# A change to a kernel

A Trainium2 kernel in raw Bass. Each change is traced through the code before it is run; then its result is given, and at the end why.

## The inputs

From the reference program:

~~~python
kernel_name = 'mk_gnn_preln_d2_gnn_r8_fe1c5e'
~~~

The reference program's inputs, by name, type and shape:

~~~text
x: float32 [6250, 128]
src: int32 [206250]
dst: int32 [206250]
edge_attr_128: float32 [206250, 128]
L0_gnn_W: float32 [128, 128]
L0_gnn_b: float32 [128]
L0_gnn_gamma: float32 [128]
L0_gnn_beta: float32 [128]
L1_gnn_u: float32 [64, 128]
L1_gnn_W1: float32 [384, 128]
L1_gnn_b1: float32 [128]
L1_gnn_W2: float32 [128, 128]
L1_gnn_b2: float32 [128]
L1_gnn_W3: float32 [128, 128]
L1_gnn_b3: float32 [128]
~~~

## The kernel

This version passes the check below. Parts that the changes do not touch are left out, as marked.

~~~python
# ... lines 1 to 3 stand in the diff
F32 = mybir.dt.float32
F32R = mybir.dt.float32r
BF16 = mybir.dt.bfloat16
F16 = mybir.dt.float16
I32 = mybir.dt.int32
I16 = mybir.dt.int16
ALU = mybir.AluOpType
ACT = mybir.ActivationFunctionType
AX = mybir.AxisListType
P = 128
GT = 5
GE = GT * P
CG = 4
CT = CG * GT
W = 32
WT = 6
CP = CT * WT
WC = 96
R = 3
QUAD = 4
EPS = 1e-5
NOWHERE = 20000.0
DB = 9
def gnn_kernel(nc, x, src, dst, edge_attr, w_gcn, b_gcn, gamma, beta, u, w1, b1, w2, b2, w3, b3, out):
    N, D = x.shape
    E = src.shape[0]
    NC = 512
    BC = NC // P
    NB = -(-N // P)
# ... lines 33 to 35 left out
    S = -(-E // (R * CT * P))
    STEPS = S + 1
    GLESS = (0, 1, 15)
    GN = STEPS - len(GLESS)
    GB = S * CG
    CC = R * S
    FULL = E // GE
    AW = N + WC
    KEYS = NB * WT
    DN = 2 * STEPS
# ... lines 46 to 56 left out
    with ExitStack() as ctx:
        def sb(name, shape, dt=F32, scope=ctx):
            return scope.enter_context(nc.sbuf_tensor(name, shape, dt))
        def bank(name, shape, scope):
# ... lines 61 to 65 left out
            def link(ins):
                count[0] += 1
                ins.then_inc(steps, 1)
                v.wait_ge(steps, count[0])
            return link
        dinv = sb("dinv", [P, NB])
        acc = sb("acc", [P, 2, AW])
# ... lines 73 to 81 left out
        dense_now = sb("dense_now", [CP, DN])
# ... lines 83 to 85 left out
        span_int = sb("span_int", [1, 2], I32)
        iota_c = sb("iota_c", [P, WC])
        iota_w = sb("iota_w", [P, W])
        ident = sb("ident", [P, P])
# ... lines 90 to 95 stand in the diff
            v.tensor_tensor(shift[:], m0, m1, ALU.subtract)
            link(v.tensor_tensor(rstd[:], s0, s1, ALU.add))
            v.tensor_scalar(mean[:], mean[:], 0.5, None, ALU.mult)
            link(v.scalar_tensor_tensor(out=shift[:], in0=shift[:], scalar=0.25, in1=shift[:],
                                        op0=ALU.mult, op1=ALU.mult))
            v.scalar_tensor_tensor(out=var[:], in0=rstd[:], scalar=1.0 / P, in1=shift[:],
                                   op0=ALU.mult, op1=ALU.add).then_inc(var_ready, 1)
# ... lines 103 to 106 left out
            v.scalar_tensor_tensor(out=shift[:], in0=mean[:], scalar=-1.0, in1=rstd[:],
                                   op0=ALU.mult, op1=ALU.mult).then_inc(norm_ready, 1)
        iota_key = sb("iota_key", [P, KEYS, 2], F16)
        iota_lo = iota_key[:, 0:P, :]
# ... lines 111 to 116 stand in the diff
        HOTS = 4
        drel_last = sb("drel_last", [P, GB, GT], I16, degree)
        iota_deg = sb("iota_deg", [P, WT, CT], I16, degree)
        iota_node = sb("iota_node", [CP, P, S], F16, degree)
# ... lines 121 to 126 left out
        hot = [sb(f"deg_hot{k}", [P, DB, WT, CT], BF16, degree) for k in range(HOTS)]
        low_hot = [sb(f"low_hot{k}", [CP, P, S], F16, degree) for k in range(R)]
        block_hot = sb("block_hot", [CP, R, NB, S], F16, degree)
        hot_ready, counted, low_made, placed_deg, deg_step = (
            sem(f"deg_{n}", degree) for n in "hot counted low_made placed step".split())
# ... lines 132 to 155 left out
        def weigh_blocks(v, r):
            whole = [CP, NB, S]
            v.tensor_tensor(block_hot[:, r], block_hot[:, r], tally[:, r * S:(r + 1) * S].unsqueeze(1)
                            .to_broadcast(whole), ALU.mult).then_inc(low_made, 1)
# ... lines 160 to 178 left out
        with ExitStack() as scope:
# ... lines 180 to 233 left out
            with nc.Block() as block:
# ... lines 235 to 329 left out
                def _(v):
# ... lines 331 to 399 left out
                    for k, first in enumerate(GLESS):
                        last = (GLESS + (STEPS,))[k + 1]
# ... lines 402 to 417 left out
                    v.scalar_tensor_tensor(out=dense_node[:, 2 * S:DN], in0=ps_x[0:CP, 3 * CC + 2 * S:3 * CC + DN],
                                           scalar=-float(WT), in1=start_all[0:CP, 1, GN:S],
                                           op0=ALU.add, op1=ALU.subtract)
                    low_nodes(v, link)
# ... lines 422 to 427 stand in the diff
                    make_low(v, 1)
                    make_hot(v, 5)
# ... lines 430 to 448 left out
                def _(act):
                    def save_turn(k):
                        act.wait_ge(turned, k + 1)
                        first = 0
                        rows = turn[k % 2] if k < 2 * R else ps_rows_t
                        if R <= k < 2 * R:
                            act.copy(rel[:, k - R], rows[:, 0:GT, 0:GB]).then_inc(turn_read, 1)
# ... lines 456 to 461 left out
                        else:
# ... lines 463 to 465 left out
                            part = slice(c * GB * GT, min((c + 1) * GB, DN * CG) * GT)
# ... lines 467 to 496 left out
                def _(pe):
                    def turn_rows(k):
# ... lines 499 to 502 left out
                        if k < R:
                            rows, by_edge = drow[:, k, :], False
                        elif k < 2 * R:
                            rows, by_edge = grow[:, k - R, :], True
                        elif k == 2 * R:
                            rows, by_edge = raw_d[:, 1, :].bitcast(F32), True
# ... lines 509 to 529 left out
                    def find_slots():
# ... lines 531 to 543 left out
                        for k in range(R):
                            first, last = (0, S) if k < 2 else (GN, S)
# ... lines 546 to 590 left out
        with ExitStack() as scope:
            ps_tally = bank("ps_tally", [P, 512], scope)
            ps_degree = bank("ps_degree", [P, 512], scope)
            with nc.If(passes > 1):
                with nc.Fori(1, passes):
                    with nc.Block() as block:
                        @block.vector
                        def _(v):
# ... lines 599 to 602 left out
                    with nc.Block() as block:
                        @block.vector
                        def _(v):
# ... lines 606 to 615 left out
                            v.tensor_tensor(dinv[:], dinv[:], ps_degree[:, 0:NB], ALU.add)
                        @block.tensor
                        def _(pe):
                            for b in range(BATCHES):
# ... lines 620 to 626 stand in the diff
            scaled = sb("scaled", [P, ROWS, NC], scope=scope)
            ps_rows = [bank(f"ps_rows{k}", [P, BC, P], scope) for k in range(ROWS)]
            ps_self = [bank(f"ps_self{k}", [P, NC], scope) for k in range(2)]
# ... lines 630 to 634 left out
            with nc.Block() as block:
                @block.gpsimd
                def _(pool):
                    pool.wait_ge(affine, 1)
                    for c in range(CHUNKS):
# ... lines 640 to 642 left out
                        pool.tensor_scalar(scaled[:, c % ROWS, 0:n], h_t[:, c * NC:c * NC + n], bn[:, 4:5], bn[:, 6:7],
                                           ALU.mult, ALU.add).then_inc(scaled_ok, 1)
                    pool.memset(acc[:, 0, NB * P:], 0.0)
                @block.tensor
                def _(pe):
# ... lines 648 to 666 left out
                def _(act):
                    act.activation(dinv[:], dinv[:], ACT.Sqrt, bias=1.0).then_inc(deg_root, 1)
                    def save_self(c):
                        n = width(c) * P
                        act.wait_ge(self_turned, c + 1)
                        act.copy(h_t[:, c * NC:c * NC + n], ps_self[c % 2][:, 0:n]).then_inc(self_saved, 1)
# ... lines 673 to 681 left out
                def _(v):
# ... lines 683 to 687 left out
                    v.tensor_tensor(bn[:, 6:7], BETA, bn[:, 5:6], ALU.subtract).then_inc(affine, 1)
                    v.wait_ge(deg_root, 1)
                    v.reciprocal(dinv[:], dinv[:]).then_inc(dinv_ok, 1)
                    v.wait_ge(dinv_ok, 1)
                    def low_part(c):
# ... lines 693 to 699 stand in the diff
                        if c >= ROWS:
                            v.wait_ge(row_out[c % ROWS], 16 * (c // ROWS))
# ... lines 702 to 711 left out
                def _(sp):
# ... lines 713 to 719 left out
        ATTRS = 8
        GATHERS = GT
# ... lines 722 to 728 stand in the diff
        FEWER_SUMS = {p: [(what, t) for what, t in pieces if what < 2] for p, pieces in SUMS.items()}
        def gathers(s):
            return 0 <= s < STEPS and s not in GLESS
        def gathered_before(s):
            return sum(gathers(k) for k in range(s))
        def chunk_of(s, j):
            if j == 2:
                return 1, gathered_before(s)
# ... lines 737 to 770 stand in the diff
            gather_in = [sem(f"gather_in{k}", scope) for k in range(GATHERS)]
            rows_saved = sem("rows_saved", scope)
            last_in = sem("last_in", scope)
            with nc.Fori(0, passes):
                with nc.Block() as block:
                    @block.vector
                    def _(v):
                        v.sem_clear(pass_step)
# ... lines 779 to 792 left out
                with nc.Fori(0, chunk_passes):
                    with nc.Block() as block:
                        @block.sync
                        def _(sp):
                            for s in (summed, rows_used, last_in, *attr_in):
# ... lines 798 to 804 stand in the diff
                            pool.dma_reset()
                            for s in (attr_hots, rows_hots, sums_saved, rows_saved, place_hots, placed, added, *gather_in):
                                pool.sem_clear(s)
                        @block.vector
                        def _(v):
                            v.sem_clear(pass_step)
# ... lines 811 to 815 left out
                    with nc.Block() as block:
                        @block.sync
                        def _(sp):
                            for a in range(CC):
                                r, c = chunk_of(*ATTR[a])
                                if a >= 2:
                                    sp.wait_ge(summed, a - 1)
# ... lines 823 to 825 left out
                                for g in range(groups, CG):
                                    sp.dma_start(attr[:, held + g, :], attr_last).then_inc(last_in, 16)
# ... lines 828 to 833 left out
                        def _(pool):
                            for s in range(GN):
                                for t in range(GT):
# ... lines 837 to 839 left out
                                    for g in range(CG):
                                        pool.indirect_dma_start(
                                            gathered[:, n % GATHERS, g, :], None, table,
                                            bass.IndirectOffsetOnAxis(ap=index[:, s * CG + g, t:t + 1], axis=0),
# ... lines 844 to 864 stand in the diff
                                    act.wait_ge(placed, attr_place(a - 1) + 1)
                                act.copy(sums_sb[:, 1, :], ps_sums[:, 1, 0:P]).then_inc(sums_saved, 1)
                            def save_rows(s):
                                k = gathered_before(s)
                                act.wait_ge(rows_used, GT * (k + 1))
                                if k >= 1:
                                    before = max(t for t in range(s) if gathers(t))
                                    act.wait_ge(placed, PLACE_NO["rows", before] + 1)
# ... lines 873 to 897 stand in the diff
                                if n >= 2:
                                    v.wait_ge(built, QUAD * (n - 1))
                                d, b = divmod(n, QUADS)
                                first = column_of(d) * CT + b * QUAD
# ... lines 902 to 908 left out
                                v.tensor_tensor(key_hot[:, n % 2],
# ... lines 910 to 912 left out
                                 .then_inc(hots, 1)
# ... lines 914 to 919 left out
                            def make_attr_hot(s, j):
                                if s + j >= 1:
                                    v.wait_ge(summed, ATTR_NO[s - 1 + j, 1 - j] + 1)
                                make_hot(attr_hot, *chunk_of(s, j)).then_inc(attr_hots, 1)
                            def make_rows_hot(s):
                                k = gathered_before(s)
                                if k >= 1:
                                    before = max(t for t in range(s) if gathers(t))
                                    v.wait_ge(summed, ATTR_NO[before, 2] + 1)
                                    v.wait_ge(rows_used, GT * k)
                                make_hot(rows_hot, 1, k).then_inc(rows_hots, 1)
                            def make_place(n, nodes):
                                if n >= 2:
                                    v.wait_ge(placed, n - 1)
# ... lines 934 to 946 stand in the diff
                            def add(what, s, r, first, last):
                                n = PLACE_NO[what, s]
# ... lines 949 to 961 stand in the diff
                                for b in range(2 * QUADS):
# ... lines 963 to 1019 stand in the diff
                                        pe.wait_ge(rows_hots, k + 1)
                                    else:
                                        pe.wait_ge(attr_hots, s * 2 + j + 1)
                                    if not (first and j == 0):
                                        pe.wait_ge(sums_saved, a)
                                    pe.wait_ge(attr_in[held], loads)
                                hot = rows_hot if j == 2 else attr_hot
# ... lines 1027 to 1030 left out
                                if t == GT - 1:
                                    ins.then_inc(summed, 1)
                            def sum_rows(k, t, first):
# ... lines 1034 to 1037 left out
                                pe.wait_ge(gather_in[t], k * (16 * CG) + 16 * CG)
                                for g in range(CG):
# ... lines 1040 to 1091 stand in the diff
                                            loads = i * 48 - (like + odd) * 24 + 16 * (a_like // 2 + 1)
# ... lines 1093 to 1110 stand in the diff
                                last = s
                                while gathers(s - 1) and gathers(s) and s % 2 and last + 2 <= STEPS\
                                        and gathers(last) and gathers(last + 1):
                                    last += 2
                                if last > s + 2:
                                    with pe.Fori((s + 1) // 2, (last + 1) // 2) as i:
                                        step(i, 1, s)
                                        step(i, 0, s + 1)
                                    s = last
# ... lines 1120 to 1135 stand in the diff
            xs = sb("xs2", [P, NB, P], scope=scope)
            stats = sb("stats2", [P, NB, 6], scope=scope)
            mean, var, rstd, shift = (sb(n, [P, NB], scope=scope) for n in ("mean2", "var2", "rstd2", "shift2"))
            w1_sb = sb("w1_sb", [P, 3, P], scope=scope)
            w2_sb, w3_sb = (sb(n, [P, P], scope=scope) for n in ("w2_sb", "w3_sb"))
            w_in, b1u_done = sem("mlp_w_in", scope), sem("mlp_b1u_done", scope)
            relu_ring, h2_ring, h2t_ring, z1_ring, z2_ring, y_ring = (
                ring(n) for n in ("relu_ring", "h2_ring", "h2t_ring", "z1_ring", "z2_ring", "y_ring"))
            ps_turn, ps_1, ps_2, ps_3 = ([bank(f"ps_{n}{k}", [P, NC], scope) for k in range(2)]
# ... lines 1145 to 1161 left out
            with nc.Block() as block:
                @block.sync
                def _(sp):
                    sp.dma_start(w1_sb[:], w1.rearrange("(k p) n -> p k n", p=P)).then_inc(w_in, 16)
                    sp.dma_start(w2_sb[:], w2).then_inc(w_in, 16)
                    sp.dma_start(w3_sb[:], w3).then_inc(w_in, 16)
# ... lines 1168 to 1171 left out
                    sp.dma_start(xs[0:TAILN, FB, :], x[FB * P:N, :]).then_inc(x_in[CHUNKS - 1], 16)
                    sp.dma_start(b3_rows[:], b3.rearrange("(a n) -> a n", a=1).to_broadcast([P, P]))\
                      .then_inc(b3_in, 16)
                    for c in range(CHUNKS):
                        sp.wait_ge(y_ready, c + 1)
                        rows_of = y_ring[:, c % 2, :].rearrange("p (b f) -> p b f", b=BC)
                        if c < CHUNKS - 1:
                            sp.dma_start(out_full[:, c * BC:(c + 1) * BC, :], rows_of).then_inc(y_out[c % 2], 16)
                        else:
                            sp.dma_start(out[FB * P:N, :], rows_of[0:TAILN, 0, :]).then_inc(y_out[c % 2], 16)
# ... lines 1182 to 1184 left out
                def _(pool):
# ... lines 1186 to 1197 left out
                def _(v):
                    link = chained(v, dve_step)
                    def add_conv(c):
                        v.wait_ge(x_in[c], 16)
                        v.wait_ge(relu_ready, c + 1)
                        for b in range(c * BC, c * BC + width(c)):
                            part = slice((b - c * BC) * P, (b - c * BC + 1) * P)
# ... lines 1205 to 1241 left out
                def _(act):
                    for c in range(CHUNKS):
# ... lines 1244 to 1250 left out
                        act.copy(acc[:, 1, c * NC:c * NC + n], ps_2[c % 2][:, 0:n]).then_inc(agg_saved, 1)
# ... lines 1252 to 1278 left out
                def _(pe):
                    for c in range(CHUNKS):
                        if c >= 2:
# ... lines 1282 to 1289 stand in the diff
                            pe.matmul(ps_3[0][:, 0:1], w1_sb[:, 2, :], U, start=True, stop=True).then_inc(b1u_done, 1)
                        n = width(c) * P
# ... lines 1292 to 1297 left out
                    for s in range(CHUNKS + M3_AT):
                        if s < CHUNKS:
# ... lines 1300 to 1302 left out
                            for k in range(width(s)):
                                part = slice(k * P, (k + 1) * P)
# ... lines 1305 to 1321 left out
                        if s >= M3_AT:
# ... lines 1323 to 1326 left out
                            for k in range(width(c)):
                                part = slice(k * P, (k + 1) * P)
# ... lines 1329 to 1352 left out
~~~

## The check

Each version is built for the chip and then run in the instruction-level simulator with its race detector on. The run must end, and the outputs must be finite and agree with the reference within bounds. A version can fail by a data race, a semaphore race, a deadlock, NaN or inf, wrong values, a read of memory that it has not written, or a refusal by the build. The simulator fills memory that was never written with NaN and refuses most reads of bytes that still belong to an earlier tile. The race detector takes semaphore waits and drains, with what follows from them, as order. Queue order serves between TensorE's matmuls and transposes, except in the row-tile case below; on another engine it does not order a compute instruction's write after an earlier compute instruction's read, whatever the distance. It also counts as data races, when nothing orders them, two engines on one PSUM bank and 32-partition quadrant, reads included; two matmuls from different row tiles of one tiling mode into one bank and quadrant; and two Pool instructions in which different Q7 cores both read or both write the same 16 partitions, the cores being counted from each operand's start partition. A wait on an engine's compute instruction covers its earlier compute instructions. Most reads of SBUF or PSUM bytes last written under another tensor's name are refused, padding included.

## Change 1, to the kernel above

~~~diff
--- before.py
+++ after.py
@@ -1,3 +1,4 @@
+import math
 from contextlib import ExitStack
 import concourse.bass as bass
 from concourse import mybir
@@ -90,6 +91,8 @@
         cols = sb("cols", [P, 8])
         B_GCN, GAMMA, BETA, B1, B2, U, b1u, eps_col = (cols[:, k:k + 1] for k in range(8))
         bn = sb("bn", [P, 8])
+        size = sb("size", [P, 3])
+        unscale = sb("unscale", [P, P])
         def layer_norm_stats(v, link, stats, mean, var, rstd, shift, var_ready, root_ready, norm_ready, meanwhile=None):
             m0, m1, s0, s1 = stats[:, :, 1], stats[:, :, 4], stats[:, :, 2], stats[:, :, 5]
             v.tensor_tensor(mean[:], m0, m1, ALU.add)
@@ -111,6 +114,18 @@
         BLOCKS = (0, 2, 1)
         def flat(tile):
             return tile[:].rearrange("p g t -> p (g t)")
+        def find_scale(v, link):
+            v.scalar_tensor_tensor(out=size[:, 0:1], in0=GAMMA, scalar=-1.0, in1=GAMMA, op0=ALU.mult, op1=ALU.max)
+            link(v.scalar_tensor_tensor(out=size[:, 1:2], in0=BETA, scalar=-1.0, in1=BETA, op0=ALU.mult, op1=ALU.max))
+            link(v.scalar_tensor_tensor(out=size[:, 0:1], in0=size[:, 0:1], scalar=math.sqrt(N) * 1.01,
+                                        in1=size[:, 1:2], op0=ALU.mult, op1=ALU.add))
+            link(v.tensor_scalar(size[:, 0:1], size[:, 0:1], 1e-25, None, ALU.max))
+            link(v.tensor_single_scalar(size[:, 0:1].bitcast(I32), size[:, 0:1].bitcast(I32), 0x7f800000, ALU.bitwise_and))
+            link(v.tensor_scalar(size[:, 1:2], size[:, 0:1], 2.0 ** -14, None, ALU.mult))
+            link(v.reciprocal(size[:, 2:3], size[:, 1:2]))
+            v.tensor_tensor(GAMMA, GAMMA, size[:, 2:3], ALU.mult)
+            v.tensor_tensor(BETA, BETA, size[:, 2:3], ALU.mult)
+            v.tensor_scalar(unscale[:], ident[:], size[:, 1:2], None, ALU.mult)
         h_t = acc[:, 0, 0:NB * P]
         xs = acc[:, 1, 0:NB * P].rearrange("p (b f) -> p b f", f=P)
         degree = ExitStack()
@@ -422,6 +437,8 @@
                     def bn_part(c):
                         v.wait_ge(lin_saved, c + 1)
                         return v.bn_stats(bstats[:, c, :], h_t[:, c * NC:min(N, (c + 1) * NC)])
+                    v.wait_ge(w_in, 16 * W_LOADS)
+                    find_scale(v, link)
                     make_low(v, 0)
                     make_hot(v, 4)
                     bn_part(0)
@@ -620,7 +637,7 @@
                                 count(pe, b, ps_tally)
                             place_degrees(pe, ps_degree)
         degree.close()
-        table_sb = sb("table_sb", [P, NB, 2, P], F32R)
+        table_sb = sb("table_sb", [P, NB, 2, P], F16)
         ROWS = 3
         with ExitStack() as scope:
             row_ring = sb("row_ring", [P, ROWS, BC, P], scope=scope)
@@ -693,7 +710,7 @@
                         n = width(c)
                         v.wait_ge(high_ready, c + 1)
                         v.tensor_tensor(table_sb[:, c * BC:c * BC + n, 1, :], row_ring[:, c % ROWS, 0:n, :],
-                                        table_sb[:, c * BC:c * BC + n, 0, :].bitcast(F32), ALU.subtract)\
+                                        table_sb[:, c * BC:c * BC + n, 0, :], ALU.subtract)\
                          .then_inc(low_ready, 1)
                     for c in range(CHUNKS):
                         n = width(c)
@@ -722,7 +739,10 @@
         QUADS = CT // QUAD
         PAIRS = CT // 2
         LAG = 2
-        PART = [range(NB * j // CT, NB * (j + 1) // CT) for j in range(CT)]
+        SLOTS = 2 * CP
+        TILES = 2 * CT
+        WIN = 2 * P
+        PART = [range(2 * NB * j // TILES, 2 * NB * (j + 1) // TILES) for j in range(TILES)]
         SUMS = {1: [(0, 0), (0, 1)], 3: [(0, 2), (0, 3)], 5: [(0, 4), (3, 0)], 7: [(3, 1)], 8: [(1, 0), (1, 1)],
                 10: [(1, 2), (1, 3)], 12: [(1, 4), (3, 2)], 14: [(2, 0), (2, 1)], 16: [(2, 2), (2, 3)],
                 18: [(2, 4), (3, 3)], 19: [(3, 4)]}
@@ -737,34 +757,33 @@
             return (2 * j, s) if s < S else (1, GN + j)
         ATTR = [(s, j) for s in range(STEPS) for j in range(3 if gathers(s) else 2)]
         ATTR_NO = {what: a for a, what in enumerate(ATTR)}
-        PLACES = [(what, t) for s in range(STEPS + 1) for what, t in (
-                      ("rows", s - 1), ("dense0", s - 1), ("attr0", s), ("attr1", s), ("dense1", s - 1))
+        PLACES = [(what, t) for s in range(STEPS + 2) for what, t in (
+                      ("rows", s - 1), ("dense0", s - 2), ("attr0", s), ("attr1", s), ("dense1", s - 2))
                   if 0 <= t < STEPS and (what != "rows" or gathers(t))]
         PLACE_NO = {what: n for n, what in enumerate(PLACES)}
-        def place_bank(n):
-            what, s = PLACES[n]
-            return int(what == "attr1" or what == "dense1" and s < STEPS - 1)
+        def place_bank(what, s):
+            return (s + (what == "rows")) % 2
         def attr_place(a):
             s, j = ATTR[a]
             return PLACE_NO["rows" if j == 2 else f"attr{j}", s]
         with ExitStack() as scope:
-            counts_sb = [sb(f"counts_sb{k}", [P, NB, CP], F32R, scope) for k in range(2)]
+            counts_sb = [sb(f"counts_sb{k}", [P, NB, SLOTS], F16, scope) for k in range(2)]
             lo_hot = sb("lo_hot", [P, 2, 2, P, 2], BF16, scope)
             key_hot = sb("key_hot", [P, 2, 2, KEYS, 2], BF16, scope)
             attr_hot = sb("attr_hot", [P, GT, CG, W], scope=scope)
             rows_hot = sb("rows_hot", [P, GT, CG, W], scope=scope)
             place_hot = sb("place_hot", [P, 2, WC], scope=scope)
-            product = sb("product", [CP, P], scope=scope)
-            product_low = sb("product_low", [CP, P], scope=scope)
+            product_t = sb("product_t", [P, SLOTS], scope=scope)
+            product = sb("product", [CP, 2, P], scope=scope)
             sums_sb = sb("sums_sb", [P, 2, P], scope=scope)
             attr = sb("attr", [P, ATTRS, GE], scope=scope)
             gathered = sb("gathered", [P, GATHERS, CG, P], scope=scope)
             ps_counts = [bank(f"ps_counts{k}", [P, 2, 512], scope) for k in range(2)]
             ps_product = [bank(f"ps_product{k}", [P, 512], scope) for k in range(2)]
             ps_sums = bank("ps_sums", [P, 2, 512], scope)
-            (pass_step, hots, built, saved, multiplied, low_saved, product_ready, attr_hots, summed, sums_saved, place_hots,
+            (pass_step, hots, built, saved, multiplied, product_saved, product_turned, product_ready, attr_hots, summed, sums_saved, place_hots,
              placed, added) = (sem(n, scope) for n in (
-                "pass_step", "hots", "built", "saved", "multiplied", "low_saved", "product_ready", "attr_hots", "summed",
+                "pass_step", "hots", "built", "saved", "multiplied", "product_saved", "product_turned", "product_ready", "attr_hots", "summed",
                 "sums_saved", "place_hots", "placed", "added"))
             rows_used, rows_hots = sem("rows_used", scope), sem("rows_hots", scope)
             attr_in = [sem(f"attr_in{k}", scope) for k in range(2)]
@@ -798,7 +817,7 @@
                                 sp.sem_clear(s)
                         @block.scalar
                         def _(act):
-                            for s in (hots, built, saved, multiplied, low_saved, product_ready):
+                            for s in (hots, built, saved, multiplied, product_saved, product_turned, product_ready):
                                 act.sem_clear(s)
                         @block.gpsimd
                         def _(pool):
@@ -844,21 +863,20 @@
                                         ).then_inc(gather_in[n % GATHERS], 16)
                         @block.scalar
                         def _(act):
-                            def save_pair(d, k):
-                                n = d * PAIRS + k
+                            def save_pair(s, k):
+                                n = s * 2 * PAIRS + k
                                 act.wait_ge(built, 2 * n + 2)
-                                if k == 0 and d >= 2:
-                                    act.wait_ge(multiplied, d - 1)
-                                act.copy(counts_sb[d % 2][:, :, 2 * k * WT:(2 * k + 2) * WT]
+                                if k == 0 and s >= 2:
+                                    act.wait_ge(multiplied, s - 1)
+                                act.copy(counts_sb[s % 2][:, :, 2 * k * WT:(2 * k + 2) * WT]
                                          .rearrange("p h (t n) -> p t h n", n=WT),
                                          ps_counts[n % 2][:, :, 0:KEYS].rearrange("p t (h n) -> p t h n", n=WT))\
                                    .then_inc(saved, 1)
-                            def save_low(d):
-                                act.wait_ge(multiplied, d + 1)
-                                if d >= 1:
-                                    act.wait_ge(product_ready, d)
-                                act.copy(product_low[:], ps_product[d % 2][0:CP, P:2 * P])\
-                                   .then_inc(low_saved, 1)
+                            def save_product(s):
+                                act.wait_ge(multiplied, s + 1)
+                                if s >= 1:
+                                    act.wait_ge(product_turned, s)
+                                act.copy(product_t[:], ps_product[s % 2][:, 0:SLOTS]).then_inc(product_saved, 1)
                             def save_sums(a):
                                 act.wait_ge(summed, a + 1)
                                 if a >= 1:
@@ -873,25 +891,24 @@
                                 act.copy(sums_sb[:, 0, :], ps_sums[:, 0, 0:P]).then_inc(rows_saved, 1)
                             for s in range(STEPS):
                                 for p in range(2 * PAIRS):
-                                    save_pair(2 * s + p // PAIRS, p % PAIRS)
-                                    if p == 0 and s >= 1:
-                                        save_low(2 * s - 2)
+                                    save_pair(s, p)
+                                    if p == 0:
+                                        if s >= 2:
+                                            save_product(s - 2)
                                         if gathers(s - 1):
                                             save_rows(s - 1)
                                     if p == 6:
                                         save_sums(ATTR_NO[s, 0])
-                                    if p == 10 and s >= 1:
-                                        save_low(2 * s - 1)
                                     if p == 13:
                                         save_sums(ATTR_NO[s, 1])
                                     if p == 19 and gathers(s):
                                         save_sums(ATTR_NO[s, 2])
                             save_rows(STEPS - 1)
-                            save_low(DN - 2)
-                            save_low(DN - 1)
+                            save_product(STEPS - 2)
+                            save_product(STEPS - 1)
                         @block.vector
                         def _(v):
-                            regs = [[v.alloc_register(f"start{k}_{j}") for j in range(R)] for k in range(2)]
+                            regs = [[v.alloc_register(f"start{k}_{j}") for j in range(R)] for k in range(3)]
                             def column_of(d):
                                 return d % 2 * S + d // 2 if d < 2 * S else d
                             def make_quad(n):
@@ -934,13 +951,15 @@
                                 rows = nodes.shape[0]
                                 v.tensor_scalar(place_hot[0:rows, n % 2, :], iota_c[0:rows, :], nodes, None,
                                                 ALU.is_equal).then_inc(place_hots, 1)
-                            def join(d):
-                                v.wait_ge(low_saved, d + 1)
-                                if d >= 1:
-                                    v.wait_ge(placed, PLACE_NO[f"dense{(d - 1) % 2}", (d - 1) // 2] + 1)
-                                v.tensor_tensor(product[:], ps_product[d % 2][0:CP, 0:P], product_low[:], ALU.add).then_inc(product_ready, 1)
-                                column = column_of(d)
-                                make_place(PLACE_NO[f"dense{d % 2}", d // 2], dense_now[:, column:column + 1])
+                            def take_product(s):
+                                v.wait_ge(product_turned, s + 1)
+                                if s >= 1:
+                                    v.wait_ge(placed, PLACE_NO["dense1", s - 1] + 1)
+                                v.tensor_copy(product[:], ps_product[s % 2][0:CP, 0:2 * P].rearrange("p (j f) -> p j f", j=2))\
+                                 .then_inc(product_ready, 1)
+                            def make_dense_place(s, j):
+                                column = column_of(2 * s + j)
+                                make_place(PLACE_NO[f"dense{j}", s], dense_now[:, column:column + 1])
                             def make_attr_place(s, j):
                                 r, c = chunk_of(s, j)
                                 make_place(attr_place(ATTR_NO[s, j]), slot_now[:, r, c:c + 1])
@@ -949,13 +968,13 @@
                                 v.wait_ge(placed, n + 1)
                                 if n >= 1:
                                     v.wait_ge(added, n)
-                                start = v.snap(regs[s % 2][r], min_val=0, max_val=N)
+                                start = v.snap(regs[s % 3][r], min_val=0, max_val=N)
                                 win = acc[:, first:last, bass.ds(start, WC)]
-                                new = ps_product[place_bank(n)][:, 2 * P + first * WC:2 * P + last * WC]\
+                                new = ps_product[place_bank(what, s)][:, WIN + first * WC:WIN + last * WC]\
                                     .rearrange("p (a n) -> p a n", n=WC)
                                 v.tensor_tensor(win, win, new, ALU.add).then_inc(added, 1)
                             def load_starts(s):
-                                v.load(regs[s % 2], starts_int[0:1, s, :])
+                                v.load(regs[s % 3], starts_int[0:1, s, :])
                             make_attr_hot(0, 0)
                             for s in range(STEPS):
                                 late = gathers(s - 1)
@@ -963,57 +982,67 @@
                                     make_quad(2 * QUADS * s + b)
                                     if b == 1 and gathers(s):
                                         make_rows_hot(s)
-                                    if b == 2 and s >= 1:
-                                        join(2 * s - 2)
+                                    if b == 2 and s >= 2:
+                                        take_product(s - 2)
+                                        make_dense_place(s - 2, 0)
                                     if b == 3:
                                         if late:
                                             add("rows", s - 1, 1, 0, 2)
                                         make_attr_place(s, 0)
                                     if b == 4:
-                                        if s >= 1:
-                                            add("dense0", s - 1, 0, 0, 1)
+                                        if s >= 2:
+                                            add("dense0", s - 2, 0, 0, 1)
                                         make_attr_hot(s, 1)
                                     if b == 5:
                                         load_starts(s)
                                         add("attr0", s, 0, 1, 2)
                                         make_attr_place(s, 1)
                                     if b == 7:
-                                        if s >= 1:
-                                            join(2 * s - 1)
+                                        if s >= 2:
+                                            make_dense_place(s - 2, 1)
                                         if s < STEPS - 1:
                                             make_attr_hot(s + 1, 0)
                                     if b == 8:
                                         add("attr1", s, 2, 1, 2)
                                     if b == 9:
-                                        if s >= 1:
-                                            add("dense1", s - 1, 2, 0, 1)
+                                        if s >= 2:
+                                            add("dense1", s - 2, 2, 0, 1)
                                         if gathers(s):
                                             make_attr_place(s, 2)
                             s = STEPS - 1
-                            join(DN - 2)
-                            add("rows", s, 1, 0, 2)
-                            add("dense0", s, 0, 0, 1)
-                            join(DN - 1)
-                            add("dense1", s, 2, 0, 1)
+                            for t in (s - 1, s):
+                                take_product(t)
+                                make_dense_place(t, 0)
+                                if t == s - 1:
+                                    add("rows", s, 1, 0, 2)
+                                make_dense_place(t, 1)
+                                add("dense0", t, 0, 0, 1)
+                                add("dense1", t, 2, 0, 1)
                         @block.tensor
                         def _(pe):
-                            def build(s, half, q, first):
-                                pair = half * PAIRS + q // 2
+                            def build(s, q, first):
+                                pair = q // 2
                                 if q % 2 == 0 and not (first and pair < 2):
                                     pe.wait_ge(saved, s * (2 * PAIRS) + pair - 1)
-                                n = half * CT + q
                                 if q % QUAD == 0:
-                                    pe.wait_ge(hots, s * (2 * QUADS) + n // QUAD + 1)
-                                b, part, c = n // QUAD % 2, n % QUAD // 2, n % 2
-                                pe.matmul(ps_counts[n // 2 % 2][:, c, 0:KEYS], lo_hot[:, b, part, :, c],
+                                    pe.wait_ge(hots, s * (2 * QUADS) + q // QUAD + 1)
+                                b, part, c = q // QUAD % 2, q % QUAD // 2, q % 2
+                                pe.matmul(ps_counts[pair % 2][:, c, 0:KEYS], lo_hot[:, b, part, :, c],
                                           key_hot[:, b, part, :, c], start=True, stop=True).then_inc(built, 1)
-                            def multiply(half, blocks):
-                                for h in blocks:
-                                    ins = pe.matmul(ps_product[half][0:CP, 0:2 * P], counts_sb[half][:, h, :],
-                                                    table_sb[:, h, :, :].rearrange("p a f -> p (a f)"),
-                                                    start=(h == 0), stop=(h == NB - 1))
-                                if blocks[-1] == NB - 1:
+                            def multiply(side, parts):
+                                for part in parts:
+                                    h, low = divmod(part, 2)
+                                    ins = pe.matmul(ps_product[side][:, 0:SLOTS], table_sb[:, h, low, :],
+                                                    counts_sb[side][:, h, :], start=(part == 0),
+                                                    stop=(part == 2 * NB - 1))
+                                if parts[-1] == 2 * NB - 1:
                                     ins.then_inc(multiplied, 1)
+                            def turn_product(s, side):
+                                pe.wait_ge(product_saved, s + 1)
+                                for j in range(2):
+                                    ins = pe.transpose(ps_product[side][0:CP, j * P:(j + 1) * P],
+                                                       product_t[:, j * CP:(j + 1) * CP], ident[:])
+                                ins.then_inc(product_turned, 1)
                             def sum_attr(s, k, a, held, loads, j, t, first):
                                 if t == 0:
                                     if j == 2:
@@ -1040,52 +1069,51 @@
                                     ins = pe.matmul(ps_sums[g * W:(g + 1) * W, 0, 0:P], rows_hot[:, t, g, :],
                                                     gathered[:, t, g, :], start=(t == 0), stop=(t == GT - 1))
                                 ins.then_inc(rows_used, 1)
-                            def place(what, n, side, first, last=False):
+                            def place(what, n, hot, side, first=False):
                                 pe.wait_ge(place_hots, n + 1)
-                                if not (first and what == "attr0"):
+                                if not first:
                                     pe.wait_ge(added, n)
-                                bank = ps_product[int(what in ("attr1", "dense1") and not last)]
+                                bank = ps_product[side]
                                 if what in ("dense0", "dense1"):
-                                    half = int(what == "dense1")
-                                    ins = pe.matmul(bank[:, 2 * P:2 * P + WC], product[:],
-                                                    place_hot[0:CP, side, :], start=True, stop=True)
+                                    ins = pe.matmul(bank[:, WIN:WIN + WC], product[:, int(what == "dense1"), :],
+                                                    place_hot[0:CP, hot, :], start=True, stop=True)
                                 else:
                                     for k in range(0 if what == "rows" else 1, 2):
-                                        ins = pe.matmul(bank[:, 2 * P + k * WC:2 * P + (k + 1) * WC], sums_sb[:, k, :],
-                                                        place_hot[:, side, :], start=True, stop=True)
+                                        ins = pe.matmul(bank[:, WIN + k * WC:WIN + (k + 1) * WC], sums_sb[:, k, :],
+                                                        place_hot[:, hot, :], start=True, stop=True)
                                 ins.then_inc(placed, 1)
-                            def place_rows(s, k, a, n, side):
+                            def place_rows(s, k, a, n, hot, side):
                                 pe.wait_ge(sums_saved, a)
                                 pe.wait_ge(rows_saved, k)
-                                pe.wait_ge(product_ready, s * 2 - 1)
-                                place("rows", n, side, False)
-                            def place_dense(s, n, side, half):
-                                pe.wait_ge(product_ready, s * 2 - 1 + half)
-                                place(f"dense{half}", n, side, False)
-                            def place_attr(s, a, n, side, j, first):
+                                pe.wait_ge(product_ready, s - 1)
+                                place("rows", n, hot, side)
+                            def place_dense(s, n, hot, side, j):
+                                pe.wait_ge(product_ready, s - 1)
+                                place(f"dense{j}", n, hot, side)
+                            def place_attr(s, a, n, hot, side, j, old):
                                 pe.wait_ge(sums_saved, a + 1)
-                                if not first:
-                                    pe.wait_ge(product_ready, s * 2 - 1 + j)
-                                place(f"attr{j}", n, side, first)
+                                if old:
+                                    pe.wait_ge(product_ready, s - 1)
+                                place(f"attr{j}", n, hot, side, not old and n == 0)
                             def step(i, odd, like):
                                 s, first = i * 2 - odd, like == 0
                                 k = s - like + gathered_before(like)
                                 a0 = s * 3 - like * 3 + ATTR_NO[like, 0]
                                 late = gathers(like - 1)
-                                n_like = PLACE_NO["attr0", like] - (0 if first else 1 + late)
+                                old = like >= 2
+                                n_like = PLACE_NO["attr0", like] - (1 + late if old else 0)
                                 n0 = s * 5 - like * 5 + n_like
+                                side = like % 2
                                 for p in range(2 * PAIRS):
-                                    half, pair = divmod(p, PAIRS)
-                                    for q in (2 * pair, 2 * pair + 1):
-                                        build(s, half, q, first)
-                                        if q == LAG and half == 0 and not first:
+                                    for q in (2 * p, 2 * p + 1):
+                                        build(s, q, first)
+                                        if q == LAG and not first:
                                             pe.wait_ge(saved, s * (2 * PAIRS))
                                             pe.wait_ge(added, n0)
-                                        if q == LAG and half == 1:
-                                            pe.wait_ge(saved, s * (2 * PAIRS) + PAIRS)
-                                            pe.wait_ge(added, 1 if first else n0 + 2 + late)
-                                        if not first or half == 1 and q >= LAG:
-                                            multiply((half + (q >= LAG)) % 2, PART[(q - LAG) % CT])
+                                        if q >= LAG and not first:
+                                            multiply(1 - side, PART[q - LAG])
+                                        if q < LAG and old:
+                                            multiply(side, PART[TILES - LAG + q])
                                     for what, t in (SUMS if gathers(like) else FEWER_SUMS).get(p, ()):
                                         if what < 3:
                                             a_like = ATTR_NO[like, what]
@@ -1093,18 +1121,19 @@
                                             sum_attr(s, k, a0 + what, a_like % 2, loads, what, t, first)
                                         else:
                                             sum_rows(k, t, gathered_before(like) == 0)
+                                    if p == 3 and old:
+                                        turn_product(s - 2, side)
                                     if p == 5 and late:
-                                        place_rows(s, k, a0, n0, n_like % 2)
-                                    if p == 6 and not first:
-                                        place_dense(s, n0 + late, (n_like + late) % 2, 0)
+                                        place_rows(s, k, a0, n0, n_like % 2, side)
+                                    if p == 6 and old:
+                                        place_dense(s, n0 + late, (n_like + late) % 2, side, 0)
+                                    n = 1 + late if old else 0
                                     if p == 8:
-                                        n = 0 if first else 1 + late
-                                        place_attr(s, a0, n0 + n, (n_like + n) % 2, 0, first)
+                                        place_attr(s, a0, n0 + n, (n_like + n) % 2, side, 0, old)
                                     if p == 15:
-                                        n = 1 if first else 2 + late
-                                        place_attr(s, a0 + 1, n0 + n, (n_like + n) % 2, 1, first)
-                                    if p == 16 and not first:
-                                        place_dense(s, n0 + 3 + late, (n_like + 3 + late) % 2, 1)
+                                        place_attr(s, a0 + 1, n0 + n + 1, (n_like + n + 1) % 2, side, 1, old)
+                                    if p == 16 and old:
+                                        place_dense(s, n0 + n + 2, (n_like + n + 2) % 2, side, 1)
                             assert PART[0][0] == 0
                             s = 0
                             while s < STEPS:
@@ -1120,16 +1149,22 @@
                                 else:
                                     step((s + 1) // 2, s % 2, s)
                                     s += 1
+                            s, side, n = STEPS, STEPS % 2, PLACE_NO["rows", STEPS - 1]
                             for q in range(LAG):
-                                multiply(0, PART[CT - LAG + q])
-                            pe.wait_ge(saved, PAIRS * DN)
-                            pe.wait_ge(added, PLACE_NO["dense1", STEPS - 2] + 1)
-                            multiply(1, range(NB))
-                            s, n = STEPS, PLACE_NO["rows", STEPS - 1]
-                            place_rows(s, GN, CC, n, n % 2)
-                            place_dense(s, n + 1, (n + 1) % 2, 0)
-                            pe.wait_ge(product_ready, DN)
-                            place("dense1", n + 2, n % 2, False, last=True)
+                                multiply(side, PART[TILES - LAG + q])
+                            pe.wait_ge(saved, 2 * PAIRS * STEPS)
+                            pe.wait_ge(added, n)
+                            for q, part in enumerate(PART):
+                                multiply(1 - side, part)
+                                if q == 10:
+                                    turn_product(s - 2, side)
+                                if q == 20:
+                                    place_rows(s, GN, CC, n, n % 2, side)
+                                    place_dense(s, n + 1, (n + 1) % 2, side, 0)
+                                    place_dense(s, n + 2, n % 2, side, 1)
+                            turn_product(s - 1, 1 - side)
+                            place_dense(s + 1, n + 3, (n + 3) % 2, 1 - side, 0)
+                            place_dense(s + 1, n + 4, (n + 4) % 2, 1 - side, 1)
         with ExitStack() as scope:
             def ring(name):
                 return sb(name, [P, 2, NC], scope=scope)
@@ -1282,8 +1317,8 @@
                             pe.wait_ge(relu_ready, c - 1)
                         for k in range(width(c)):
                             b = c * BC + k
-                            ins = pe.transpose(ps_turn[c % 2][:, k * P:(k + 1) * P], acc[:, 0, b * P:(b + 1) * P],
-                                               ident[:])
+                            ins = pe.matmul(ps_turn[c % 2][:, k * P:(k + 1) * P], acc[:, 0, b * P:(b + 1) * P],
+                                            unscale[:], start=True, stop=True)
                         ins.then_inc(conv_turned, 1)
                         if c == 0:
                             pe.wait_ge(w_in, 48)
~~~

### Trace

1. Diff, in order.
- `math` import; new SBUF `size` [P,3], `unscale` [P,P].
- `find_scale`: rescales GAMMA and BETA in place by a power of two, builds `unscale`. It is called in the first vector block after `w_in`.
- `table_sb` F32R to F16; `low_part` loses its bitcast.
- `SLOTS`=240, `TILES`=40, `WIN`=256; `PART` has 40 ranges over 2·NB parts.
- `PLACES` delays dense by one more step; `place_bank` becomes step parity.
- `counts_sb` F16 [P,NB,240]; `product_t`, two-part `product`; `product_saved` and `product_turned` replace `low_saved`.
- ACT: `save_product` replaces `save_low`. DVE: `take_product`, three register sets. PE: transposed multiply, `turn_product`, new places and tail.
- The transpose of `acc[:, 0]` becomes a matmul with `unscale`.

2. `find_scale` hazards. Op 1 (`size0`) has no link, but op 2's link waits and covers earlier instructions. Every later dependent read follows a `link`. The in-place GAMMA write follows the linked reads. The closing three writes are unlinked, and the shown BN line reading BETA stands in a later Block. Is `ident` ready for DVE? Its writer is left out. DVE has just used `ps_x` and called `low_nodes`, which come after PE turns that use an identity, so the order looks transitive, though the lines are unseen. What `w_in` covers is unseen too.

3. Scale arithmetic. `size0` = 1.01·sqrt(N)·|gamma|+|beta|, floored at 1e-25. The AND with 0x7f800000 keeps the exponent, and the Trainium skill says bitwise ops pass raw bits and take a raw immediate. Values are below 2·2^e; dividing by 2^(e-14) gives less than 32768, under the F16 maximum. The floor gives a reciprocal near 2^98, finite. The high/low F16 pair leaves about 22 bits, so accuracy holds. Gathered rows and self terms appear to come from the same scaled rows, so acc row 0 is uniformly scaled. Row 1 holds edge attributes and is not touched. `acc[:,0].T @ unscale` gives acc[n,m]·size[n], which undoes it per feature. This closes.

4. Matmul shapes. lhsT `table_sb[:,h,low,:]` is 128×128 F16 and rhs is 128×240 F16; the output [128,240] fits one bank. K is 128. `start` at part 0 and `stop` at 2·NB-1. Counts are integers of at most 128, as the hots are one-hot over 128 edges, so F16 is exact. Transposes take `product_t[:,0:120]` and `[:,120:240]` to [120,128] at columns 0 and 128. Windows occupy 256..447. All bytes read by `take_product` are written.

5. Space. Per partition, `counts_sb` keeps its size (120·4 = 240·2 bytes), `table_sb` halves, `product_t`+`product` exceed the two old tiles by 960 bytes, `unscale` and `size` add 524. The last scope shrinks for any NB of at least 3. The first scopes' total cannot be formed.

6. Place numbering. `PLACE_NO["rows", STEPS-1]` must exist, and it does: STEPS is 28, and 27 is not in `GLESS`. Step 0: attr0=0, attr1=1. Step 1: 2, 3. Step 2 (not late): dense0(0)=4, attr0=5, attr1=6, dense1(0)=7. PE for like=2: n_like=5-1=4; dense0 at 4, n=1, attr0 at 5, attr1 at 6, dense1 at n0+n+2=7. Late step: rows n0, dense0 n0+1, attr n0+2, n0+3, dense1 n0+4. Five places a step make `s * 5` right in the Fori; two steps give ten, so hot parity repeats. Step 16 (`gathers(15)` false) matches the step-2 shape.

7. Banks. In step s, PE multiplies product s-1 into bank (s-1)%2 from q=2; everything else uses bank s%2. Could DVE still be reading bank (s-1)%2? `pe.wait_ge(added, n0)` at q==LAG covers every add of step s-1, and those follow the take of s-3. For s=1, n0=2 covers both attr adds in bank 0. The remaining parts at q=0,1 go to bank s%2 before any place, so no place's `start` clears an open group.

8. Product chain, step s≥2. At q=1 `multiplied` reaches s-1. ACT does `save_pair(s,0)`, which waits for exactly that, then `save_product(s-2)`; PE's turn at p=3 waits `product_saved` s-1; DVE's `take_product(s-2)` waits `product_turned` s-1. `place_rows`, `place_dense` and old `place_attr` wait `product_ready` s-1, so PE writes the bank only after DVE has read it. Is `product_t` overwritten early? `save_product` waits `product_turned` ≥ its s. Is `product`? `take_product` waits dense1 of the previous product placed. Closed both ways.

9. Deadlock in a middle step. DVE b=2 needs PE p=3 (q=7, quad 1), already made. b=3's add of rows needs p=5 (q=11, quad 2). b=4 needs p=6 (quad 3). b=5 needs p=8 (q=17, quad 4), with attr0's hot made at b=3. dense1's hot is made at b=7, PE uses it at p=16 (quad 8), and DVE adds at b=9. `make_place` at b=2 waits `placed` n-1, satisfied by the preceding step's finished place. PE at q=2 of step s needs adds that DVE issued before that step's quads. No cycle.

10. Registers. `load_starts(s)` at b=5 overwrites set s%3, that of s-3, whose last use was dense1(s-3) at b=9 of step s-1. rows(s-1) and dense(s-2) use the other two sets.

11. Tail. Bank side=STEPS%2 holds product STEPS-2; its last parts raise `multiplied` to STEPS-1. PE waits `saved` 20·STEPS and `added` n. At q=10 it turns after ACT's `save_product(STEPS-2)`; at q=20 it waits `product_ready` STEPS-1. DVE makes hot n+1, adds rows (n), makes hot n+2 and adds both; PE's waits `added` n, n+1, n+2 alternate with these. Then `multiplied`=STEPS, turn, take STEPS-1, places n+3 and n+4. make n+4 waits `placed` n+3, that is place n+2, done. Banks agree: (STEPS-1)%2 = 1-side. The open group meanwhile is in the other bank. It ends.

12. Semaphores across passes: `product_saved`, `product_turned` and `product_ready` are cleared by ACT in the clearing block; no clear was lost.

13. Weighing: no fault found in printed lines. The riskiest new access is PE's multiply into the bank whose windows DVE has just read; `pe.wait_ge(added, n0)` closes it. Left over are the unseen lines around `w_in`, `ident` and early-scope space. The version is expected to pass.

Verdict before the run: it passes the check (chance of passing: 79 in 100).

### Result

The version passed the check. It also gave the right result on a Trainium2 chip.

## Why change 1 passed

A near version deadlocked:

~~~text
DeadlockException: Deadlock detected!
simulate(): machine quiescent with 5 timeline(s) still parked — deadlock:
  Core 0: DVE waits for PE, PE waits for DVE.
  The program has branches, so an instruction said to be still to come may never run.
  Core 0: DVE is stuck at I-7836 (EventSemaphore, just before kernel.py:975): placed (Sem170) is 132 and must be >= 133. PE I-7961 (Matmult, kernel.py:1081) adds 1 on each pass of its loop, and PE is stuck in that loop at I-11005; 46 more instructions would add to it.
[cut]
~~~

From that version to this one:

~~~diff
--- before.py
+++ after.py
@@ -1011,8 +1011,9 @@
                                             make_attr_place(s, 2)
                             s = STEPS - 1
-                            add("rows", s, 1, 0, 2)
                             for t in (s - 1, s):
                                 take_product(t)
                                 make_dense_place(t, 0)
+                                if t == s - 1:
+                                    add("rows", s, 1, 0, 2)
                                 make_dense_place(t, 1)
                                 add("dense0", t, 0, 0, 1)
~~~

The place where the near version broke is the tail handshake. `place_rows` on PE waits `pe.wait_ge(product_ready, s - 1)`. With s = `STEPS` this needs `STEPS - 1` increments, and the last of them comes from `take_product(STEPS - 2)`. DVE's rows `add` waits `v.wait_ge(placed, n + 1)`, so `take_product` must stand before `add("rows", s, 1, 0, 2)`. In the passing version it does: the add sits under `if t == s - 1:`, after `take_product(t)` and `make_dense_place(t, 0)`.

The near version issued that add before the loop. Its message has DVE waiting for `placed` to go from 132 to at least 133, so n = 132. That fits `PLACE_NO["rows", STEPS-1]`: with 5·`STEPS` − 3 places in all and four after this one, `STEPS` is 28. PE could not place the rows until DVE took the product, and DVE could not take it until the rows were placed. The printed part of the message does not name PE's wait at I-11005. By the code it is the `product_ready` one in `place_rows`, which has had only `STEPS - 2` of its `STEPS - 1` increments, while the adds and hots that PE waits for earlier were already issued. The moved add is the only shown difference.

The rule, that a wait must not precede on its own engine the increment its counterpart needs, follows from the code.

The trace in hindsight. The forecast was right. Step 11 decided it: it walked the tail with `product_ready` at `STEPS-1` and the rows add after hot n+1. It did not say that `take_product` must come before that add, the order on which the near version failed, and step 13 ranked another access as riskiest. Step 2 rested on left-out lines for `ident` and `w_in`, step 4 on left-out one-hot code for exact F16 counts, step 3 on a guess about which rows carry the scale, and step 5 could not total the early scopes. The pass and the chip result settle these for this kernel's inputs.

To carry over. When a pipeline stage is delayed by a step, trace its drained tail apart from the loop: for each wait on one engine, check that the increment the other engine needs first is not issued later on the waiting engine.
